# A change to a kernel

A Trainium2 kernel in raw Bass. Each change is traced through the code before it is run; then its result is given, and at the end why.

## The inputs

From the reference program:

~~~python
kernel_name = 'mk_vit_tower_d1_tok_img768_r4_7cfedf'
~~~

The reference program's inputs, by name, type and shape:

~~~text
x: float32 [64, 12, 224, 224]
L0_tok_channel_weights: float32 [12, 192]
L0_attn_w_qkv: float32 [192, 576]
L0_attn_w_proj: float32 [192, 192]
L0_attn_b_proj: float32 [192]
L0_ffn_router_w: float32 [8, 192]
L0_ffn_w1: float32 [8, 192, 768]
L0_ffn_b1: float32 [8, 768]
L0_ffn_w2: float32 [8, 768, 192]
L0_ffn_b2: float32 [8, 192]
~~~

## The kernel

This version passes the check below. Parts that the changes do not touch are left out, as marked.

~~~python
from contextlib import ExitStack
import numpy as np
import concourse.bass as bass
from concourse import mybir
ALU = mybir.AluOpType
ACT = mybir.ActivationFunctionType
F32 = mybir.dt.float32
BF16 = mybir.dt.bfloat16
I32 = mybir.dt.int32
U32 = mybir.dt.uint32
AX = mybir.AxisListType
B, C, IMG, PATCH = 64, 12, 224, 16
G = IMG // PATCH
NTOK = G * G
E = 192
HEADS, HD = 12, 16
NE, FF = 8, 768
EPS = 1e-5
IPS = 4
STEPS = B // IPS
TOK = NTOK // 2
NT = 2 * IPS
EIGHTH = PATCH * PATCH // 8
GROUPS = IPS * C // 16
NSUM = GROUPS * NTOK
U = C + 1
NF = U * (U + 1) // 2
FOFF = [sum(U - a for a in range(i)) for i in range(U)]
HV = HD + 1
NV = HEADS * HV
ATT = E + U
KA = (ATT + 1) // 2
KB = ATT - KA
RES = E + NE
ROW = E + NE + 1
T = 512
TP = T // 128
MC = FF // 128
KH = E // 2
KC = E - 128 + 1
FB = 5
TOKENS = B * NTOK
CAP = TOKENS + T
IDLE = NE * CAP
CHUNKS = 14
XSLOTS = 7
HALVES = 2
SUMS = NSUM // (CHUNKS * HALVES)
TILES_PER_STEP = 3
PRO = 4
WIDE = 2
MIDDLE = (STEPS - PRO + WIDE) * TILES_PER_STEP
TU = TP // 2
TAIL = 7
TILES = MIDDLE + TAIL * TILES_PER_STEP
# ... lines 56 to 60 left out
_C = {}
_W = 0
# ... lines 63 to 68 left out
CONSTS = _W
def constants():
    c = np.zeros((128, CONSTS), np.float32)
    def put(name, a, rows):
        o, w = _C[name]
        c[:rows, o:o + w] = np.asarray(a, np.float32).reshape(rows, w)
    put("ident", np.eye(128), 128)
    w = IPS * C
    put("mixinit", np.eye(w, 2 * w), w)
    put("spread", np.tile(np.eye(C), (1, IPS)), C)
    put("block", np.kron(np.eye(IPS), np.ones((C, C))), w)
    first = np.zeros((U, NF))
    second = np.zeros((U, NF))
    once = np.ones(NF)
    for i in range(U):
        for k in range(i, U):
            f = FOFF[i] + k - i
            first[i, f] = second[k, f] = 1
            if i == k:
                once[f] = 0.5
    put("self", np.concatenate([first * once, second], 1), U)
    put("selg", np.concatenate([first * once, second, second * once, first], 1), U)
    e00 = np.zeros((U, U))
    e00[0, 0] = 1
    put("e00", e00, U)
    wv = np.zeros((U, HEADS, HV))
    wv[0, :, HD] = 1
    put("wvinit", wv, U)
    put("iota", np.tile(np.arange(NE), (128, 1)), 128)
    put("base", np.tile(np.arange(NE) * CAP, (128, 1)), 128)
    t = np.arange(NT)
    put("ids", (t % IPS) * NTOK + (t // IPS) * TOK + np.arange(TOK)[:, None], TOK)
    put("tri", np.arange(TOK)[:, None] < np.where(np.arange(128) < TOK, np.arange(128), 0), TOK)
    pad = np.arange(TOKENS, TOKENS + T, dtype=np.int32).reshape(128, TP)
    return c, pad
STEP_ALONE = """S1 S2 P P S3 P P P P P P P P P P P S4 S5 P P P P S6.0 S6.1 S6.2 S6.3 S7.0 P P S7.1 S8.0 S8.1 S8.2 P S8.3 P
    S10 R V.0 V.1 V.2 P V.3 P P S11 P S9 Q0 Q1 P P Q2 P Q3""".split()
ORDER = [
    """S1 P P L J M2 S2 P N0 N1 N2 X0 M3 N3 P P X1 P S3 S4 P I M4 M5 P P Y N4 S5 N5""".split(),
    """M0 M1 M2 X0 S6.0 P S6.1 N0 N1 S6.2 P M3 X1 N2 P N3 P S6.3 S7.0 <A S7.1 P P S8.0 L M4 M5 J S8.1 P P P P""".split(),
    """M0 S8.2 S8.3 S10 R <A P <N4 <N5 <Y M1 M2 <I V.0 S11 N0 P X0 M3 V.1 S9 N1 V.2 N2 Q0 P V.3 X1 M4 Q1 Q2 P
       Q3 L P I P M5""".split(),
    """M0 <A <Y <N3 <N4 <N5 <J P P P M1""".split(),
]
LAST = """P S1 S2 S3 P P P P P P P P P S4 S5 P P P G0 S6.0 S6.1 S6.2 S6.3 S7.0 P S7.1 P G4 P P S8.0 S8.1 S8.2 S8.3 S10
    R V.0 V.1 V.2 P V.3 P P P S11 P G2 S9 Q0 P Q1 Q2 Q3 P G3 P P P P""".split()
TAIL_ORDER = [
    """N0 M2 X0 M3 X1 L J N1 M4 M5""".split(),
    """M0 M1 <N2 <Y M2 <N3 <N4 <N5 <I N0 N1 X0 M3 L X1 N2 J M4 I M5 <A N3 N4 N5""".split(),
    """M0 <Y <A M1 M2 X0 N0 M3 X1 N1 M4 M5 N2 L J A N3 N4 I N5 Y""".split(),
    """M0 M1""".split(),
]
PARTS = CHUNKS * HALVES
assert STEP_ALONE.count("P") == sum(o.count("P") for o in ORDER) == LAST.count("P") == PARTS
def vit_layer(nc, x, cw, w_qkv, w_proj, b_proj, router, w1, w2, b2, consts, padids, out):
    rows_d = nc.dram_tensor("rows_d", [IDLE + T, ROW], F32, kind="Internal").ap()
    b2_d = nc.dram_tensor("b2_d", [NE, 3, E], BF16, kind="Internal").ap()
    with ExitStack() as ctx:
        def sb(name, shape, dt=F32):
            return ctx.enter_context(nc.sbuf_tensor(name, shape, dt))
        def sem(name):
            return ctx.enter_context(nc.semaphore(name))
        ps = ctx.enter_context(nc.psum_tensor("ps", [128, 8, 512], F32))
# ... lines 132 to 140 left out
        b2s = sb("b2s", [NE, 3, E], BF16)
        pad = sb("pad", [128, TP, ROW])
        padi = sb("padi", [128, TP], I32)
        xbuf = sb("xbuf", [128, XSLOTS, HALVES, SUMS, EIGHTH])
# ... lines 145 to 177 left out
        sloti = sb("sloti", [TOK, 2 * NT], I32)
        rows = sb("rows", [TOK, NT, ROW])
        endi = sb("endi", [1, NE], I32)
        cons = sb("cons", [128, NE])
        pend = sb("pend", [128, NE])
        pmax = sb("pmax", [128, NE])
        pidx = sb("pidx", [128, NE], U32)
        pick = sb("pick", [128, 8])
        hotE = sb("hotE", [128, 3, NE])
        tmpE = sb("tmpE", [128, NE])
        seli = sb("seli", [1, 3, 2], I32)
        avail = sb("avail", [128, NE])
        xr = sb("xr", [128, 3, TP, ROW])
        w1a = sb("w1a", [128, 3, FF])
        w1b = sb("w1b", [KC, 3, FF])
        w2a = sb("w2a", [128, NE, MC, E])
        b2t = sb("b2t", [128, NE, E], BF16)
        xa = sb("xa", [128, 3, T])
        xb = sb("xb", [KC, 3, T])
        hid = sb("hid", [128, 3, T])
        ridx = sb("ridx", [128, 3, TP], I32)
        gmul = sb("gmul", [128, TP, NE])
        gate = sb("gate", [128, 3, TP])
        ys = sb("ys", [128, 3, TP, E])
        def part_of(t):
            flat = t.rearrange("p a b -> p (a b)") if len(t.shape) == 3 else t.rearrange("p a b c -> p (a b c)")
            used = [0]
            def view(rows, *dims):
                n = int(np.prod(dims))
                used[0] += n
                v = flat[0:rows, used[0] - n:used[0]]
                names = " ".join("abc"[:len(dims)])
                return v.rearrange(f"p ({names}) -> p {names}", **{k: d for k, d in zip("abc", dims)})
            return view
        in_hid, in_xr = part_of(hid[:]), part_of(xr[:])
        repeat = in_hid(IPS * C, IPS * C * 8)
        resT = in_hid(KH, 4, KA)
        qk = in_hid(HD, 2, HEADS, U)
        atmp = in_hid(NF, 2, NF)
        amat = in_hid(U, HEADS, U)
        afac = in_xr(NF, 2, 2 * NF).rearrange("p a (b f) -> p a b f", b=2)
        cws, cwc, rts = in_xr(C, E), in_xr(C, E), in_xr(NE, E)
        b2f = in_xr(NE, 2, E)
        gram, cwT, rtT = in_xr(C, C + IPS * C), in_xr(KH, 2, U), in_xr(KH, 2, NE)
        pos = prod[:].rearrange("p t c -> p (t c)")[:, 0:NT * NE]
        bmat = ys[0:U].rearrange("p a n e -> p (a n e)")[:, 0:HEADS * 2 * NF].rearrange("p (h f) -> p h f", h=HEADS)
        wqkv = w1a[0:KH].rearrange("p b f -> p (b f)")[:, 0:2 * 3 * E].rearrange("p (a f) -> p a f", a=2)
        def const(name, rows=128):
            o, w = _C[name]
            return cst[0:rows, o:o + w]
        d_cst, d_cw, d_w, d_b2, d_pad = sem("d_cst"), sem("d_cw"), sem("d_w"), sem("d_b2"), sem("d_pad")
        d_x = [sem(f"d_x{i}") for i in range(XSLOTS)]
        d_h1, d_scat, d_add = sem("d_h1"), sem("d_scat"), sem("d_add")
        d_rows = [sem(f"d_rows{i}") for i in range(3)]
        d_w1 = [sem(f"d_w1_{i}") for i in range(3)]
        d_w2 = sem("d_w2")
        SETUP = {
            "pool": ["zeros", "fills", "pad"],
            "dve": ["copies", "cwc", "router", "cwT", "rtT", "gram", "wide", "mix", "mixg", "b2", "amat"]
# ... lines 237 to 242 left out
        def given(engine, name, ins):
            ins.then_inc(s_set[engine], 1)
        def set_wait(eng, engine, name):
            eng.wait_ge(s_set[engine], SETUP[engine].index(name) + 1)
# ... lines 247 to 262 left out
        s_slots = sem("slots_ready")
        s_pick = sem("tile_picked")
        s_free = sem("adds_landed")
        s_idx = sem("row_numbers_kept")
        s_xt, s_xa, s_xd = sem("rows_turned"), sem("xT_by_act"), sem("xT_by_dve")
        s_h, s_hT = sem("hidden_ready"), sem("hidden_gelu")
        s_n, s_y, s_ys = sem("chunk_added"), sem("y_ready"), sem("y_scaled")
        s_gate = sem("gate_ready")
        s_avail = sem("lists_counted")
        s_waits = sem("waits_passed")
        s_ends = sem("list_ends_ready")
        NUMB, TURN, RESB = (1, 2, 0, 1), (2, 0, 1, 2), (0, 1, 2, 0)
        USES = ("M0", "M1", "M2", "X0", "M3", "X1", "M4", "M5")
        def bank(b, name):
            return 3 + (len(USES) * b + USES.index(name)) % 3
        in_tail = [False]
        at_end = [False]
        def groups(j):
            if isinstance(j, int):
                return TP if j < MIDDLE else TU
            return TU if in_tail[0] else TP
        def ybank(g, b, n):
            return 6 + n // 2 if g == TP else (0, 6, 7)[b % 3]
        def yout(g, b, n):
            return ps[:, ybank(g, b, n), (n % 2) * E:(n % 2 + 1) * E]
        def adds_before(j):
            if groups(j) == TP:
                return j * (16 * TP) + 16 * TP
            return (j - MIDDLE) * (16 * TU) + 16 * TP * (MIDDLE + 1)
        def factors(h):
            return ps[0:NF, 3 + h % FB, 0:4 * NF].rearrange("p (a b f) -> p b a f", a=2, b=2)
        now = [0, -1]
        def loads_to(ahead, each):
            return (now[0] + (now[1] + ahead) // TILES_PER_STEP) * each + each
        wv3 = const("wvinit", U).rearrange("p (h v) -> p h v", h=HEADS)
        outv = out[0:TOKENS].rearrange("(b h p) e -> b p h e", h=2, p=TOK)
        def tiles_do(eng, handlers, s=None, i=None, with_tiles=True, with_step=True, pooling=True, last=False):
            part = 0
            lists = [LAST if last else STEP_ALONE]
            if with_tiles:
                lists = TAIL_ORDER if at_end[0] else ORDER
            for b, names in enumerate(lists):
                for name in names:
                    before = name[0] == "<"
                    if name[before] in "LJMXNYAI":
                        if with_tiles and name[before] in handlers:
                            now[:] = [i, b - before]
                            handlers[name[before]](i * TILES_PER_STEP + b - before, (b - before) % 3,
                                                   *([int(name[before + 1:])] if name[before + 1:] else []))
                    elif name[0] == "P":
                        if with_step and pooling and "P" in handlers:
                            handlers["P"](s, part)
                        part += 1
                    elif with_step:
                        stage, quarter = (name.split(".") + [""])[0:2] if name[0] != "Q" else ("Q", name[1:])
                        if stage in handlers:
                            handlers[stage](s, *([int(quarter)] if quarter else []))
        def schedule(eng, handlers, before_tail=None):
            tiles_do(eng, handlers, s=0, with_tiles=False)
            with eng.Fori(1, PRO - 1) as s:
# ... lines 323 to 337 left out
        def after_first(s):
            return not isinstance(s, int) or s > 0
        def later(stage):
            return lambda s, *a: stage(s, *a) if after_first(s) else None
        def wait_first(eng, signal, value):
            eng.wait_ge(signal, value)
            eng.sem_inc(s_waits, 1)
        block = ctx.enter_context(nc.Block())
        @block.sync
        def _(sp):
            sp.dma_start(cst[:], consts).then_inc(d_cst, 16)
            def load_chunk(s, k):
                sp.dma_start(xbuf[:, k % XSLOTS].rearrange("p h n w -> p (h n w)"),
                             x[bass.ds(s * (CHUNKS * 128) + k * 128, 128)]).then_inc(d_x[k % XSLOTS], 16)
            weights = [
                (wqkv, w_qkv.rearrange("(h p) f -> p h f", p=KH)),
# ... lines 354 to 379 left out
            def P(s, p):
                k = p // HALVES + XSLOTS
                if p % HALVES == HALVES - 1 and (k < CHUNKS or steps_left[0]):
                    sp.wait_ge(s_pooled, s * PARTS + PARTS + p + 1)
                    load_chunk(s + 1 + k // CHUNKS, k % CHUNKS)
            def load_rows(j, buf, listed, first=False):
                wait_first(sp, s_pick, j + 1)
                row = sp.value_load(seli[0:1, buf, 1:2], min_val=0, max_val=IDLE)
                if not first:
                    wait_first(sp, s_xt, j * 2 - 2)
                    wait_first(sp, s_idx, j - 1)
                wait_first(sp, d_scat, listed * (32 * NT))
                sp.wait_ge(d_h1, listed * 32)
                g = groups(j)
                sp.dma_start(xr[:, buf, 0:g], rows_d[bass.ds(row, 128 * g)]
                             .rearrange("(p n) c -> p n c", n=g)).then_inc(d_rows[buf], 16)
            def load_w1(j, buf, first=False):
                e = sp.value_load(seli[0:1, buf, 0:1], min_val=0, max_val=NE - 1)
                if not first:
                    wait_first(sp, s_hT, j * MC - 2 * MC + 2)
                sp.dma_start(w1a[:, buf], w1[bass.ds(e, 1), 0:128]
                             .rearrange("b p f -> p (b f)")).then_inc(d_w1[buf], 16)
                sp.dma_start(w1b[:, buf], w1[bass.ds(e, 1), 128:128 + KC]
                             .rearrange("b p f -> p (b f)")).then_inc(d_w1[buf], 16)
            listed = [None]
            steps_left = [True]
            def L(j, b):
                load_rows(j + 2, (b + 2) % 3, listed[0])
            def J(j, b):
                load_w1(j + 2, (b + 2) % 3)
            def S10(s):
                if isinstance(s, int) and s < PRO - 1:
                    for e in range(s * NE // (PRO - 1), (s + 1) * NE // (PRO - 1)):
                        sp.dma_start(w2a[:, e].rearrange("p m f -> p (m f)"), w2[e]).then_inc(d_w2, 16)
                sp.wait_ge(s_h1, s * IPS + IPS)
                for hf in range(2):
                    sp.dma_start(outv[bass.ds(s * IPS, IPS), :, hf].rearrange("b p e -> p b e"),
                                 h1s[:, hf * IPS:(hf + 1) * IPS, 0:E]).then_inc(d_h1, 16)
            def G4(s):
                for j in range(2):
                    load_rows(j, j, PRO - 1, first=True)
                    load_w1(j, j, first=True)
# ... lines 422 to 432 left out
            for e in range(NE):
                end = sp.value_load(endi[0:1, e:e + 1], min_val=e * CAP,
                                    max_val=e * CAP + TOKENS)
                sp.dma_start(rows_d[bass.ds(end, T)].rearrange("(p n) c -> p n c", n=TP), pad[:]).then_inc(d_pad, 16)
            sp.wait_ge(d_pad, 32 + 16 * NE)
            listed[0] = STEPS
            at_end[0] = True
            for i in range(WIDE):
                tiles_do(sp, handlers, i=i + MIDDLE // TILES_PER_STEP - WIDE, with_step=False)
            in_tail[0] = True
            with sp.Fori(0, TAIL) as i:
                tiles_do(sp, handlers, i=i + MIDDLE // TILES_PER_STEP, with_step=False)
            in_tail[0] = at_end[0] = False
            sp.wait_ge(d_add, adds_before(TILES))
            for buf in range(3):
                loads = (TILES + 4 - buf) // 3
                sp.wait_ge(d_rows[buf], 16 * loads)
                sp.wait_ge(d_w1[buf], 32 * loads)
        @block.gpsimd
        def _(pool):
            pool.sem_inc(s_free, 2)
            given("pool", "zeros", nc.gpsimd.memset(pad[:], 0.0))
            nc.gpsimd.memset(phi[:, :, 0:1], 1.0)
            nc.gpsimd.memset(att[:, :, ATT - 1:ATT], 1.0)
            nc.gpsimd.memset(mask[:], 0.0)
            nc.gpsimd.memset(ones[:], 1.0)
            nc.gpsimd.memset(cwT[:, :, 0:1], 0.0)
            nc.gpsimd.memset(b2t[:], 0.0)
            given("pool", "fills", nc.gpsimd.memset(rstd1[:], 1.0))
            pool.wait_ge(d_w, 16 * 7)
            set_wait(pool, "pool", "zeros")
            given("pool", "pad", nc.gpsimd.tensor_copy(pad[:, :, ROW - 1:ROW].bitcast(I32), padi[:].unsqueeze(2)))
            def Q(s, q):
                if q == 0:
                    wait_first(pool, s_norm, s * 4 + 4)
                    wait_first(pool, s_slots, s + 1)
                for t in (2 * q, 2 * q + 1):
                    for k in range(2):
                        pool.indirect_dma_start(
                            rows_d, bass.IndirectOffsetOnAxis(ap=sloti[:, k * NT + t:k * NT + t + 1], axis=0),
                            rows[:, t, :], None).then_inc(d_scat, 16)
            def A(j, b):
                g = groups(j)
                pool.wait_ge(d_add, adds_before(j))
                pool.sem_inc(s_free, 1)
                pool.wait_ge(s_idx, j + 1)
                wait_first(pool, s_ys, j * TP + 2 * TP)
                for n in range(g):
                    pool.indirect_dma_start(
                        out, bass.IndirectOffsetOnAxis(ap=ridx[:, b, n:n + 1], axis=0),
                        ys[:, b, n, :], None, compute_op=ALU.add).then_inc(d_add, 16)
            def G0(s):
                wait_first(pool, d_pad, 32)
                for n in range(TP):
                    pool.indirect_dma_start(
                        out, bass.IndirectOffsetOnAxis(ap=padi[:, n:n + 1], axis=0),
                        pad[:, n, 0:E], None, compute_op=ALU.add).then_inc(d_add, 16)
            schedule(pool, {"Q": Q, "A": A, "G0": G0})
        @block.scalar
        def _(act):
# ... lines 493 to 506 left out
            def S3(s):
                act.wait_ge(s_g, s + 1)
                copy(gts[:].rearrange("p i f -> p (i f)"), ps[0:U, 0, 0:IPS * NF]).then_inc(s_gts, 1)
                act.wait_ge(s_phT, s + 1)
                copy(phiT[:].rearrange("p (a b) -> p a b", a=2), ps[0:NF, 1:3, 0:IPS * TOK]).then_inc(s_phTs, 1)
            def S4(s):
                act.wait_ge(s_gw, s + 1)
                copy(gws[:].rearrange("p (a b) v -> p a (b v)", a=2), ps[0:NF, 0:2, 0:2 * NV]).then_inc(s_gws, 1)
            def S5(s):
                act.wait_ge(s_u, s + 1)
                hh = HEADS // 2
                w = hh * IPS * HV
                copy(us[:, 0:hh].rearrange("p h i v -> p (h i v)"), ps[0:NF, 2, 0:w])
                copy(us[:, hh:HEADS].rearrange("p h i v -> p (h i v)"), ps[0:NF, 0, 0:w]).then_inc(s_us, 1)
            def S7(s, g):
                act.wait_ge(s_turn, s * 4 + 2 * g + 1)
                copy(attA[:, g * IPS * TOK:(g + 1) * IPS * TOK],
                     ps[0:KA, TURN[2 * g], 0:IPS * TOK]).then_inc(s_tA, 1)
            def S8(s, q):
                if q == 0:
                    if after_first(s):
                        act.wait_ge(d_h1, s * 32)
                act.wait_ge(s_res, s * 4 + q + 1)
                copy(h1s[:, 2 * q:2 * q + 2, :],
                     ps[0:TOK, RESB[q], 0:2 * RES].rearrange("p (a r) -> p a r", a=2)).then_inc(s_h1, 1)
            def V(s, q):
                if q == 0:
                    act.wait_ge(s_gap, s + 1)
                    nc.scalar.activation(th[:], gap[:], ACT.Tanh, scale=0.5).then_inc(s_th, 1)
                    if after_first(s):
                        act.wait_ge(d_scat, s * (32 * NT))
                for t in (2 * q, 2 * q + 1):
                    last = nc.scalar.activation(rows[:, t, 0:E], h1s[:, t, 0:E], ACT.Identity,
                                                bias=shift2[:, t:t + 1], scale=rstd2[:, t:t + 1])
                last.then_inc(s_norm, 1)
            def M(j, b, m):
                act.wait_ge(s_h, j * MC + m + 1)
                act.wait_ge(s_n, j * MC + m + 1)
                g = groups(j)
                nc.scalar.activation(hid[:, m % 3, 0:128 * g], ps[:, bank(b, f"M{m}"), 0:128 * g],
                                     ACT.Gelu).then_inc(s_hT, 1)
            def X(j, b, q):
                if q == 1:
                    return
                nb = (b + 1) % 3
                g = groups(j + 1)
                act.wait_ge(s_xt, j * 2 + 3)
                copy(xa[:, nb, 0:128 * g], ps[:, bank(b, "X0"), 0:128 * g]).then_inc(s_xa, 1)
            def Y(j, b):
                act.wait_ge(s_gate, j + 1)
                act.wait_ge(s_free, j + 1)
                g = groups(j)
                for i in range(g):
                    if i == 0 and g == TP:
                        act.wait_ge(s_y, j + 1)
                    elif i == g - 2:
                        act.wait_ge(s_n, j * MC + MC + 3)
                    nc.scalar.activation(ys[:, b, i, :], yout(g, b, i), ACT.Copy,
                                         scale=gate[:, b, i:i + 1]).then_inc(s_ys, TP // g)
            def G2(s):
                now[:] = [0, -1]
                X(-1, -1, 0)
            def G3(s):
                now[:] = [0, 0]
                M(0, 0, 0)
                M(0, 0, 1)
            set_wait(act, "pe", "bmat")
            given("act", "bmat", copy(bmat.rearrange("p (a b) f -> p a (b f)", b=2), ps[0:U, 0:6, 0:4 * NF]))
            for h in range(HEADS):
                set_wait(act, "pe", f"factors{h}")
                if h >= 2:
                    set_wait(act, "dve", f"score{h - 2}")
                given("act", f"factors{h}", copy(afac[:, h % 2], factors(h)[:, 1]))
                if h == 1:
                    S3(0)
                elif h == 7:
                    S4(0)
            schedule(act, {"S3": later(S3), "S4": later(S4), "S5": S5, "S7": S7, "S8": S8, "V": V, "M": M,
                           "X": X, "Y": Y, "G2": G2, "G3": G3})
        @block.tensor
        def _(pe):
            mm = nc.tensor.matmul
            ident = const("ident")
            pe.sem_inc(s_n, 3)
            def turn(dst, src):
                n = src.shape[0]
                return nc.tensor.transpose(dst, src, ident[0:n, 0:n])
            set_wait(pe, "dve", "router")
            for hf in range(2):
                cols = slice(hf * KH, (hf + 1) * KH)
                turn(ps[0:KH, 0, hf * C:(hf + 1) * C], cwc[:, cols])
                last = turn(ps[0:KH, 0, 64 + hf * NE:64 + (hf + 1) * NE], rts[:, cols])
            given("pe", "turned", last)
            set_wait(pe, "pool", "fills")
            set_wait(pe, "dve", "cwT")
            for hf in range(2):
                last = mm(ps[0:C, 2, 0:C], cwT[:, hf, 1:U], cwT[:, hf, 1:U], start=hf == 0, stop=hf == 1)
            given("pe", "gram", last)
            set_wait(pe, "dve", "gram")
# ... lines 606 to 642 left out
            def S1(s):
                pe.wait_ge(s_pooled, s * PARTS + PARTS)
                for hf in range(2):
                    for g in range(GROUPS):
                        o = g * NTOK + hf * TOK
                        last = mm(ps[0:TOK, 1, hf * 96:(hf + 1) * 96], red[:, o:o + TOK], mixg[:, g],
                                  start=g == 0, stop=g == GROUPS - 1)
                last.then_inc(s_mix, 1)
            def S3(s):
                pe.wait_ge(s_phi, s + 1)
                for i in range(IPS):
                    for hf in range(2):
                        t = hf * IPS + i
                        last = mm(ps[0:U, 0, i * NF:(i + 1) * NF], phi[:, t, 0:U], phi[:, t, :],
                                  start=hf == 0, stop=hf == 1)
                last.then_inc(s_g, 1)
                for t in range(NT):
                    last = turn(ps[0:NF, 1 + t // IPS, (t % IPS) * TOK:(t % IPS + 1) * TOK], phi[:, t, :])
                last.then_inc(s_phT, 1)
            def S4(s):
                pe.wait_ge(s_gts, s + 1)
                pe.wait_ge(s_phTs, s + 1)
                for i in range(IPS):
                    last = mm(ps[0:NF, i // 2, (i % 2) * NV:(i % 2 + 1) * NV], gts[:, i, :],
                              const("wvinit", U), start=True, stop=True)
                last.then_inc(s_gw, 1)
            def S5(s):
                pe.wait_ge(s_gws, s + 1)
                for h in range(HEADS):
                    w = IPS * HV
                    bank, o = (2, h) if h < HEADS // 2 else (0, h - HEADS // 2)
                    last = mm(ps[0:NF, bank, o * w:(o + 1) * w].rearrange("p (i v) -> p i v", i=IPS),
                              score[:, h, :], gws[:, :, h * HV:(h + 1) * HV], start=True, stop=True)
                last.then_inc(s_u, 1)
            def S6(s, q):
                if q == 0:
                    pe.wait_ge(s_us, s + 1)
                elif q == 3:
                    pe.wait_ge(s_att, s * 4 + 1)
                for t in (2 * q, 2 * q + 1):
                    last = mm(ps[0:TOK, NUMB[q], (t % 2) * NV:(t % 2 + 1) * NV],
                              phiT[:, t * TOK:(t + 1) * TOK], us[:, :, t % IPS, :], start=True, stop=True)
                    if t % 2:
                        last.then_inc(s_num, 1)
            def S7(s, g):
                for c in range(2):
                    k, w, o = 2 * g + c, (KA, KB)[c], (0, KA)[c]
                    pe.wait_ge(s_att, s * 4 + (2, 3, 4, 4)[k])
                    if k == 3:
                        pe.wait_ge(s_tA, s * 2 + 1)
                    for i in range(IPS):
                        last = turn(ps[0:w, TURN[k], i * TOK:(i + 1) * TOK], att[:, g * IPS + i, o:o + w])
                    last.then_inc(s_turn, 1)
            def S8(s, q):
                pe.wait_ge(s_tA, s * 2 + (1, 2, 2, 2)[q])
                pe.wait_ge(s_tB, s * 2 + (1, 1, 2, 2)[q])
                if q == 3:
                    pe.wait_ge(s_h1, s * 4 + 1)
                for t in (2 * q, 2 * q + 1):
                    o = ps[0:TOK, RESB[q], (t % 2) * RES:(t % 2 + 1) * RES]
                    mm(o, attA[:, t * TOK:(t + 1) * TOK], resA[:], start=True, stop=False)
                    last = mm(o, attB[:, t * TOK:(t + 1) * TOK], resB[:], start=False, stop=True)
                last.then_inc(s_res, 1)
            def S9(s):
                pe.wait_ge(s_mask, s + 1)
                w = (NT + 1) * NE
                mm(ps[:, 2, 0:w], tri[:], mask[:], start=True, stop=False)
                for k in range(1, NT + 1):
                    last = mm(ps[:, 2, k * NE:w], ones[0:TOK], mask[:, 0:w - k * NE], start=False, stop=k == NT)
                last.then_inc(s_rank, 1)
            def M(j, b, m):
                if m == 0:
                    pe.wait_ge(d_w1[b % 3], loads_to(0, 32))
                    pe.wait_ge(s_xa, j + 1)
                    pe.wait_ge(s_xd, j + 1)
                elif m == 4:
                    pe.wait_ge(s_xa, j + 2)
                else:
                    pe.wait_ge(s_hT, j * MC + {1: 1, 2: 2, 3: 4, 5: 6}[m])
                g = groups(j)
                cols = slice(m * 128, (m + 1) * 128)
                o = ps[:, bank(b, f"M{m}"), 0:128 * g]
                mm(o, w1a[:, b, cols], xa[:, b, 0:128 * g], start=True, stop=False)
                mm(o, w1b[:, b, cols], xb[:, b, 0:128 * g], start=False, stop=True).then_inc(s_h, 1)
            def X(j, b, q, first=False):
                nb = (b + 1) % 3
                if q == 0:
                    pe.wait_ge(d_rows[nb], loads_to(1, 16))
                if not first:
                    pe.wait_ge(s_hT, j * MC + (3, 5)[q])
                lo, hi = ((0, 128), (128, ROW - 1))[q]
                for n in range(groups(j + 1)):
                    last = turn(ps[0:hi - lo, bank(b, f"X{q}"), n * 128:(n + 1) * 128], xr[:, nb, n, lo:hi])
                last.then_inc(s_xt, 1)
            expert = {}
            def N(j, b, m):
                if m == 0:
                    expert[b % 3] = pe.value_load(seli[0:1, b % 3, 0:1], min_val=0, max_val=NE - 1)
                w = w2a[:, bass.ds(expert[b % 3], 1), m, :].rearrange("p a f -> p (a f)")
                pe.wait_ge(s_hT, j * MC + m + 3)
                g = groups(j)
                for n in range(g):
                    cols = slice(n * 128, (n + 1) * 128)
                    if m == 0 and n % 2 == 0:
                        pe.wait_ge(s_ys, j * TP + (n + 2 if g == TP else 0))
                        mm(ps[:, ybank(g, b, n), 0:2 * E].rearrange("p (a e) -> p a e", a=2), ones[:],
                           b2t[:, bass.ds(expert[b % 3], 1), :].to_broadcast([128, 2, E]), start=True, stop=False)
                    last = mm(yout(g, b, n), hid[:, m % 3, cols], w, start=False,
                              stop=m == MC - 1 and n % 2 == 1)
                    if m == MC - 1 and n == 1 and g == TP:
                        last.then_inc(s_y, 1)
                last.then_inc(s_n, 1)
            def G2(s):
                now[:] = [0, -1]
                X(-1, -1, 0, first=True)
                X(-1, -1, 1, first=True)
            def G3(s):
                pe.wait_ge(d_w2, 16 * NE)
                pe.wait_ge(d_b2, 32)
                now[:] = [0, 0]
                M(0, 0, 0)
                M(0, 0, 1)
            set_wait(pe, "dve", "amat")
            for h in range(HEADS):
                last = mm(ps[0:U, h // 2, (h % 2) * 2 * NF:(h % 2 + 1) * 2 * NF], amat[:, h, :],
                          const("self", U), start=True, stop=True)
            given("pe", "bmat", last)
# ... lines 770 to 788 left out
        def _(dve):
            V = nc.vector
# ... lines 791 to 793 left out
            def mark(ins, kind="step"):
                pos_[kind] += 1
                return ins.then_inc(own_sem[kind], 1)
            def own(i, kind="step", alone=False):
                wait = wait_first if alone else type(dve).wait_ge
                wait(dve, own_sem[kind], i * links[kind] + pos_[kind])
            def bc(ap, n):
                return ap.unsqueeze(len(ap.shape)).to_broadcast(list(ap.shape) + [n])
            def P(s, p, first=False):
                k, h = p // HALVES, p % HALVES
                if p == 0 and not first:
                    dve.wait_ge(s_mix, s + 1)
                if h == 0:
                    dve.wait_ge(d_x[k % XSLOTS], (s + 1) * (16 * CHUNKS // XSLOTS) + 16 * (k // XSLOTS) + 16)
                V.tensor_reduce(red[:, p * SUMS:(p + 1) * SUMS], xbuf[:, k % XSLOTS, h], AX.X,
                                ALU.add).then_inc(s_pooled, 1)
            n_set = [0]
            n_early = [0]
            def link(ins):
                n_set[0] += 1
                ins.then_inc(s_dvs, 1)
                dve.wait_ge(s_dvs, n_set[0])
            pooled = iter(range(PARTS))
            def pool_first(n):
                for _ in range(n):
                    P(-1, next(pooled), first=True)
            dve.wait_ge(d_cst, 16)
            V.tensor_copy(repeat.rearrange("p (k u) -> p k u", u=8),
                          const("ident", IPS * C)[:, 0:IPS * C].unsqueeze(2).to_broadcast([IPS * C, IPS * C, 8]))
            V.memset(xb[KC - 1:KC], 1.0)
            V.tensor_copy(base[:], const("base"))
            V.tensor_copy(cons[:], const("base"))
            V.tensor_copy(ids[:], const("ids", TOK))
            given("dve", "copies", V.tensor_copy(tri[:], const("tri", TOK)))
            dve.wait_ge(d_cw, 32)
            link(V.tensor_reduce(small[:, 0:1], cws[:], AX.X, ALU.add))
            link(V.tensor_scalar(small[:, 1:2], small[:, 0:1], -1.0 / E, None, ALU.mult))
            given("dve", "cwc", V.tensor_scalar(cwc[:], cws[:], small[:, 1:2], None, ALU.add))
            link(V.tensor_reduce(smallr[:, 0:1], rts[:], AX.X, ALU.add))
            link(V.tensor_scalar(smallr[:, 1:2], smallr[:, 0:1], -1.0 / E, None, ALU.mult))
            given("dve", "router", V.tensor_scalar(rts[:], rts[:], smallr[:, 1:2], None, ALU.add))
            pool_first(1)
            set_wait(dve, "pe", "turned")
            given("dve", "cwT", V.tensor_copy(cwT[:, :, 1:U], ps[0:KH, 0, 0:2 * C].rearrange("p (a c) -> p a c", a=2)))
            given("dve", "rtT", V.tensor_copy(rtT[:], ps[0:KH, 0, 64:64 + 2 * NE].rearrange("p (a c) -> p a c", a=2)))
            pool_first(1)
            set_wait(dve, "pe", "gram")
            given("dve", "gram", V.tensor_scalar(gram[:, 0:C], ps[0:C, 2, 0:C], 1.0 / E, None, ALU.mult))
            set_wait(dve, "pe", "wide")
            given("dve", "wide", V.tensor_copy(gram[:, C:C + IPS * C], ps[0:C, 2, 64:64 + IPS * C]))
# ... lines 844 to 857 left out
            def inverse_root(s, y, v):
                mark(V.tensor_scalar(y.bitcast(I32), v.bitcast(I32), -0.5, float(0x5f3759df), ALU.mult, ALU.add))
                own(s)
                for _ in range(3):
                    mark(V.tensor_tensor(newton[:, 0], y, y, ALU.mult))
                    own(s)
                    mark(V.scalar_tensor_tensor(out=newton[:, 1], in0=newton[:, 0], scalar=-0.5, in1=v,
                                                op0=ALU.mult, op1=ALU.mult))
                    own(s)
                    mark(V.scalar_tensor_tensor(out=y, in0=newton[:, 1], scalar=1.5, in1=y,
                                                op0=ALU.add, op1=ALU.mult))
                    own(s)
# ... lines 870 to 890 left out
            def S6(s, q):
                dve.wait_ge(s_num, s * 4 + q + 1)
                num = ps[0:TOK, NUMB[q], 0:2 * NV].rearrange("p (a h v) -> p a h v", a=2, h=HEADS)
                if q:
                    dve.wait_ge(s_att, s * 4 + q)
                mark(V.reciprocal(rden[:].unsqueeze(3), num[:, :, :, HD:HV]))
                own(s)
                V.tensor_tensor(att[:, 2 * q:2 * q + 2, 0:E].rearrange("p a (h d) -> p a h d", h=HEADS),
                                num[:, :, :, 0:HD], bc(rden[:], HD), ALU.mult).then_inc(s_att, 1)
            def S7(s, g):
                dve.wait_ge(s_turn, s * 4 + 2 * g + 2)
                V.tensor_copy(attB[:, g * IPS * TOK:(g + 1) * IPS * TOK],
                              ps[0:KB, TURN[2 * g + 1], 0:IPS * TOK]).then_inc(s_tB, 1)
            def S8(s, q):
                dve.wait_ge(s_h1, s * 4 + q + 1)
                for t in (2 * q, 2 * q + 1):
                    V.bn_stats(stats[:, t, :], h1s[:, t, 0:E])
                    last = V.max(top[:, t, :], h1s[:, t, E:RES])
                mark(last)
# ... lines 910 to 925 left out
            def R(s):
                inverse_root(s, rstd2[:], var2[:])
                V.scalar_tensor_tensor(out=shift2[:].unsqueeze(2), in0=mv[:, :, 0:1], scalar=-1.0,
                                       in1=rstd2[:].unsqueeze(2), op0=ALU.mult, op1=ALU.mult)
                V.tensor_tensor(gap[:], gap[:], rstd2[:], ALU.mult).then_inc(s_gap, 1)
# ... lines 931 to 960 left out
            def count_rows(n):
                V.tensor_copy(avail[:], base[:]).then_inc(s_avail, 1)
                wait_first(dve, s_avail, n)
            primed = []
            def S1(s):
                pos_["step"] = 0
                if primed:
                    count_rows(s - PRO + 2)
            def L(j, b):
                nb = (b + 2) % 3
                pos_["pick"] = 0
                def then(ins, alone=False):
                    mark(ins, "pick")
                    own(j + 2, "pick", alone)
# ... lines 975 to 977 left out
                V.tensor_copy(pick[:, 0:1], pidx[:, 0:1])
                then(V.tensor_scalar(pick[:, 1:2], pmax[:, 0:1], 0.0, None, ALU.is_le))
                then(V.tensor_scalar(hotE[:, nb], const("iota"), pick[:, 0:1], None, ALU.is_equal))
                then(V.tensor_tensor(tmpE[:], hotE[:, nb], cons[:], ALU.mult))
                V.tensor_reduce(pick[:, 2:3], tmpE[:], AX.X, ALU.add)
                then(V.scalar_tensor_tensor(out=cons[:], in0=hotE[:, nb], scalar=float(128 * groups(j + 2)), in1=cons[:],
                                            op0=ALU.mult, op1=ALU.add))
                then(V.tensor_scalar(pick[:, 3:4], pick[:, 2:3], -1.0, float(IDLE), ALU.mult, ALU.add))
                then(V.scalar_tensor_tensor(out=pick[:, 4:5], in0=pick[:, 3:4], scalar=pick[:, 1:2],
                                            in1=pick[:, 2:3], op0=ALU.mult, op1=ALU.add))
                V.tensor_copy(seli[0:1, nb, 0:1], pick[0:1, 0:1])
                V.tensor_copy(seli[0:1, nb, 1:2], pick[0:1, 4:5]).then_inc(s_pick, 1)
                assert pos_["pick"] == links["pick"], pos_
            def X(j, b, q, first=False):
                nb = (b + 1) % 3
                g = groups(j + 1)
                if q == 0:
                    dve.wait_ge(d_rows[nb], loads_to(1, 16))
                    if not first:
                        dve.wait_ge(s_gate, j + 1)
                    mark(V.tensor_tensor(gmul[:, 0:g], xr[:, nb, 0:g, E:E + NE],
                                         hotE[:, nb].unsqueeze(1).to_broadcast([128, g, NE]), ALU.mult), "gate")
                    pos_["gate"] = 1
                    own(j + 1, "gate")
                    V.tensor_reduce(gate[:, nb, 0:g], gmul[:, 0:g], AX.X, ALU.add).then_inc(s_gate, 1)
                else:
                    dve.wait_ge(s_xt, j * 2 + 4)
                    V.tensor_copy(xb[0:KC - 1, nb, 0:128 * g],
                                  ps[0:KC - 1, bank(b, "X1"), 0:128 * g]).then_inc(s_xd, 1)
            def I(j, b):
                nb = (b + 1) % 3
                dve.wait_ge(s_free, j + 2)
                g = groups(j + 1)
                V.tensor_copy(ridx[:, nb, 0:g].unsqueeze(2),
                              xr[:, nb, 0:g, ROW - 1:ROW].bitcast(I32)).then_inc(s_idx, 1)
            def G0(s):
                count_rows(1)
                L(-2, -2)
                L(-1, -1)
            def G2(s):
                now[:] = [0, -1]
                primed.append(True)
                X(-1, -1, 0, first=True)
                X(-1, -1, 1)
                I(-1, -1)
            def list_ends():
                V.tensor_copy(endi[:], base[0:1, :]).then_inc(s_ends, 1)
                count_rows(STEPS - PRO + 2)
# ... lines 1026 to 1033 left out
            for h in range(HEADS):
                if h in (2, 4, 6, 8, 10):
                    for _ in range(3 if h == 2 else 1):
                        P(0, n_early[0])
                        n_early[0] += 1
# ... lines 1039 to 1043 left out
            set_wait(dve, "dve", f"score{HEADS - 1}")
            given("dve", "score", V.tensor_scalar(score[0:1, :, 0:1], score[0:1, :, 0:1], 0.5, None, ALU.add))
            def P_left(s, p):
                if after_first(s) or p >= n_early[0]:
                    P(s, p)
            schedule(dve, {"P": P_left, "S1": later(S1), "S2": later(S2), "S6": S6, "S7": S7, "S8": S8, "S10": S10, "R": R,
                           "S11": S11, "S9": S9, "L": L, "X": X, "I": I, "G0": G0, "G2": G2},
                     before_tail=list_ends)
    return nc
_INS = ["x", "L0_tok_channel_weights", "L0_attn_w_qkv", "L0_attn_w_proj", "L0_attn_b_proj", "L0_ffn_router_w",
        "L0_ffn_w1", "L0_ffn_w2", "L0_ffn_b2"]
def kernel(**inputs):
    import concourse.bacc as bacc
    from concourse.bass_utils import run_bass_kernel_spmd as run
    nc = bacc.Bacc("TRN2", target_bir_lowering=False, num_devices=1)
    arrays, args = {}, []
    def give(name, a):
        arrays[name] = np.ascontiguousarray(a)
        args.append(nc.dram_tensor(name, arrays[name].shape, mybir.dt.from_np(arrays[name].dtype),
                                   kind="ExternalInput").ap())
    for name in _INS:
        a = np.asarray(inputs[name])
        if name == "L0_ffn_w1":
            a = np.concatenate([a, np.asarray(inputs["L0_ffn_b1"])[:, None]], 1)
        elif name == "L0_ffn_w2":
            a = a.reshape(NE, MC, 128, E).transpose(0, 2, 1, 3).reshape(NE, 128, MC * E)
        elif name == "x":
            a = a.reshape(STEPS, GROUPS, 16, G, 8, 2, G, PATCH).transpose(0, 2, 4, 1, 3, 6, 5, 7)
            a = a.reshape(STEPS, 128, CHUNKS, HALVES * SUMS * EIGHTH).transpose(0, 2, 1, 3)
            a = a.reshape(STEPS * CHUNKS * 128, HALVES * SUMS * EIGHTH)
        give(name, a)
    for name, a in zip(("consts", "padids"), constants()):
        give(name, a)
    args.append(nc.dram_tensor("result", (TOKENS + T, E), F32, kind="ExternalOutput").ap())
    vit_layer(nc, *args)
    got = run(nc, [arrays], core_ids=[0]).results[0]["result"]
    return got[:TOKENS].reshape(B, NTOK, E)
~~~

## The check

Each version is built for the chip and then run in the instruction-level simulator with its race detector on. The run must end, and the outputs must be finite and agree with the reference within bounds. A version can fail by a data race, a semaphore race, a deadlock, NaN or inf, wrong values, a read of memory that it has not written, or a refusal by the build. The simulator fills memory that was never written with NaN and refuses most reads of bytes that still belong to an earlier tile.

## Change 1, to the kernel above

~~~diff
--- before.py
+++ after.py
@@ -37,7 +37,8 @@
 TP = T // 128
 MC = FF // 128
 KH = E // 2
-KC = E - 128 + 1
+KC = E - 128
+W1W = FF + FF // 2 + MC
 FB = 5
 TOKENS = B * NTOK
 CAP = TOKENS + T
@@ -188,12 +189,11 @@
         seli = sb("seli", [1, 3, 2], I32)
         avail = sb("avail", [128, NE])
         xr = sb("xr", [128, 3, TP, ROW])
-        w1a = sb("w1a", [128, 3, FF])
-        w1b = sb("w1b", [KC, 3, FF])
+        w1r = sb("w1r", [128, 3, W1W])
         w2a = sb("w2a", [128, NE, MC, E])
         b2t = sb("b2t", [128, NE, E], BF16)
         xa = sb("xa", [128, 3, T])
-        xb = sb("xb", [KC, 3, T])
+        xb = sb("xb", [128, 3, T])
         hid = sb("hid", [128, 3, T])
         ridx = sb("ridx", [128, 3, TP], I32)
         gmul = sb("gmul", [128, TP, NE])
@@ -221,7 +221,7 @@
         gram, cwT, rtT = in_xr(C, C + IPS * C), in_xr(KH, 2, U), in_xr(KH, 2, NE)
         pos = prod[:].rearrange("p t c -> p (t c)")[:, 0:NT * NE]
         bmat = ys[0:U].rearrange("p a n e -> p (a n e)")[:, 0:HEADS * 2 * NF].rearrange("p (h f) -> p h f", h=HEADS)
-        wqkv = w1a[0:KH].rearrange("p b f -> p (b f)")[:, 0:2 * 3 * E].rearrange("p (a f) -> p a f", a=2)
+        wqkv = w1r[0:KH].rearrange("p b f -> p (b f)")[:, 0:2 * 3 * E].rearrange("p (a f) -> p a f", a=2)
         def const(name, rows=128):
             o, w = _C[name]
             return cst[0:rows, o:o + w]
@@ -272,7 +272,7 @@
         s_waits = sem("waits_passed")
         s_ends = sem("list_ends_ready")
         NUMB, TURN, RESB = (1, 2, 0, 1), (2, 0, 1, 2), (0, 1, 2, 0)
-        USES = ("M0", "M1", "M2", "X0", "M3", "X1", "M4", "M5")
+        USES = ("M0", "M1", "M2", "M3", "X0", "X1", "M4", "M5")
         def bank(b, name):
             return 3 + (len(USES) * b + USES.index(name)) % 3
         in_tail = [False]
@@ -397,9 +397,7 @@
                 e = sp.value_load(seli[0:1, buf, 0:1], min_val=0, max_val=NE - 1)
                 if not first:
                     wait_first(sp, s_hT, j * MC - 2 * MC + 2)
-                sp.dma_start(w1a[:, buf], w1[bass.ds(e, 1), 0:128]
-                             .rearrange("b p f -> p (b f)")).then_inc(d_w1[buf], 16)
-                sp.dma_start(w1b[:, buf], w1[bass.ds(e, 1), 128:128 + KC]
+                sp.dma_start(w1r[:, buf], w1[bass.ds(e, 1)]
                              .rearrange("b p f -> p (b f)")).then_inc(d_w1[buf], 16)
             listed = [None]
             steps_left = [True]
@@ -447,7 +445,7 @@
             for buf in range(3):
                 loads = (TILES + 4 - buf) // 3
                 sp.wait_ge(d_rows[buf], 16 * loads)
-                sp.wait_ge(d_w1[buf], 32 * loads)
+                sp.wait_ge(d_w1[buf], 16 * loads)
         @block.gpsimd
         def _(pool):
             pool.sem_inc(s_free, 2)
@@ -544,14 +542,15 @@
                 act.wait_ge(s_n, j * MC + m + 1)
                 g = groups(j)
                 nc.scalar.activation(hid[:, m % 3, 0:128 * g], ps[:, bank(b, f"M{m}"), 0:128 * g],
-                                     ACT.Gelu).then_inc(s_hT, 1)
+                                     ACT.Gelu, bias=w1r[:, b, W1W - MC + m:W1W - MC + m + 1]).then_inc(s_hT, 1)
             def X(j, b, q):
-                if q == 1:
-                    return
                 nb = (b + 1) % 3
                 g = groups(j + 1)
-                act.wait_ge(s_xt, j * 2 + 3)
-                copy(xa[:, nb, 0:128 * g], ps[:, bank(b, "X0"), 0:128 * g]).then_inc(s_xa, 1)
+                act.wait_ge(s_xt, j * 2 + q + 3)
+                if q == 0:
+                    copy(xa[:, nb, 0:128 * g], ps[:, bank(b, "X0"), 0:128 * g]).then_inc(s_xa, 1)
+                else:
+                    copy(xb[KC:128, nb, 0:128 * g], ps[KC:128, bank(b, "X1"), 0:128 * g]).then_inc(s_xa, 1)
             def Y(j, b):
                 act.wait_ge(s_gate, j + 1)
                 act.wait_ge(s_free, j + 1)
@@ -566,6 +565,7 @@
             def G2(s):
                 now[:] = [0, -1]
                 X(-1, -1, 0)
+                X(-1, -1, 1)
             def G3(s):
                 now[:] = [0, 0]
                 M(0, 0, 0)
@@ -711,28 +711,32 @@
                     last = mm(ps[:, 2, k * NE:w], ones[0:TOK], mask[:, 0:w - k * NE], start=False, stop=k == NT)
                 last.then_inc(s_rank, 1)
             def M(j, b, m):
-                if m == 0:
-                    pe.wait_ge(d_w1[b % 3], loads_to(0, 32))
-                    pe.wait_ge(s_xa, j + 1)
-                    pe.wait_ge(s_xd, j + 1)
-                elif m == 4:
-                    pe.wait_ge(s_xa, j + 2)
-                else:
-                    pe.wait_ge(s_hT, j * MC + {1: 1, 2: 2, 3: 4, 5: 6}[m])
+                if m % 2:
+                    return
                 g = groups(j)
-                cols = slice(m * 128, (m + 1) * 128)
-                o = ps[:, bank(b, f"M{m}"), 0:128 * g]
-                mm(o, w1a[:, b, cols], xa[:, b, 0:128 * g], start=True, stop=False)
-                mm(o, w1b[:, b, cols], xb[:, b, 0:128 * g], start=False, stop=True).then_inc(s_h, 1)
+                for c in (m, m + 1):
+                    if c == 0:
+                        pe.wait_ge(d_w1[b % 3], loads_to(0, 16))
+                        pe.wait_ge(s_xa, j * 2 + 2)
+                        pe.wait_ge(s_xd, j + 1)
+                    elif c == 5:
+                        pe.wait_ge(s_xa, j * 2 + 3)
+                    else:
+                        pe.wait_ge(s_hT, j * MC + {1: 1, 2: 2, 3: 3, 4: 6}[c])
+                    mm(ps[:, bank(b, f"M{c}"), 0:128 * g], w1r[:, b, c * 128:(c + 1) * 128], xa[:, b, 0:128 * g],
+                       start=True, stop=False)
+                for c in (m, m + 1):
+                    rows_of = slice(c % 2 * KC, (c % 2 + 1) * KC)
+                    mm(ps[:, bank(b, f"M{c}"), 0:128 * g], w1r[rows_of, b, FF + m * 64:FF + (m + 2) * 64],
+                       xb[rows_of, b, 0:128 * g], start=False, stop=True).then_inc(s_h, 1)
             def X(j, b, q, first=False):
                 nb = (b + 1) % 3
                 if q == 0:
                     pe.wait_ge(d_rows[nb], loads_to(1, 16))
                 if not first:
-                    pe.wait_ge(s_hT, j * MC + (3, 5)[q])
-                lo, hi = ((0, 128), (128, ROW - 1))[q]
+                    pe.wait_ge(s_hT, j * MC + (4, 5)[q])
                 for n in range(groups(j + 1)):
-                    last = turn(ps[0:hi - lo, bank(b, f"X{q}"), n * 128:(n + 1) * 128], xr[:, nb, n, lo:hi])
+                    last = turn(ps[:, bank(b, f"X{q}"), n * 128:(n + 1) * 128], xr[:, nb, n, q * KC:q * KC + 128])
                 last.then_inc(s_xt, 1)
             expert = {}
             def N(j, b, m):
@@ -820,7 +824,6 @@
             dve.wait_ge(d_cst, 16)
             V.tensor_copy(repeat.rearrange("p (k u) -> p k u", u=8),
                           const("ident", IPS * C)[:, 0:IPS * C].unsqueeze(2).to_broadcast([IPS * C, IPS * C, 8]))
-            V.memset(xb[KC - 1:KC], 1.0)
             V.tensor_copy(base[:], const("base"))
             V.tensor_copy(cons[:], const("base"))
             V.tensor_copy(ids[:], const("ids", TOK))
@@ -1001,9 +1004,8 @@
                     own(j + 1, "gate")
                     V.tensor_reduce(gate[:, nb, 0:g], gmul[:, 0:g], AX.X, ALU.add).then_inc(s_gate, 1)
                 else:
-                    dve.wait_ge(s_xt, j * 2 + 4)
-                    V.tensor_copy(xb[0:KC - 1, nb, 0:128 * g],
-                                  ps[0:KC - 1, bank(b, "X1"), 0:128 * g]).then_inc(s_xd, 1)
+                    dve.wait_ge(s_xa, j * 2 + 4)
+                    V.tensor_copy(xb[0:KC, nb, 0:128 * g], xb[KC:128, nb, 0:128 * g]).then_inc(s_xd, 1)
             def I(j, b):
                 nb = (b + 1) % 3
                 dve.wait_ge(s_free, j + 2)
@@ -1064,7 +1066,9 @@
     for name in _INS:
         a = np.asarray(inputs[name])
         if name == "L0_ffn_w1":
-            a = np.concatenate([a, np.asarray(inputs["L0_ffn_b1"])[:, None]], 1)
+            side = a[:, 128:].reshape(NE, KC, MC // 2, 2, 128).transpose(0, 3, 1, 2, 4).reshape(NE, 128, FF // 2)
+            bias = np.asarray(inputs["L0_ffn_b1"]).reshape(NE, MC, 128).transpose(0, 2, 1)
+            a = np.concatenate([a[:, 0:128], side, bias], 2)
         elif name == "L0_ffn_w2":
             a = a.reshape(NE, MC, 128, E).transpose(0, 2, 1, 3).reshape(NE, 128, MC * E)
         elif name == "x":
~~~

### Trace

Step 1. The diff in order.
- Constants: KC 65→64, W1W = 768+384+6 = 1158.
- SBUF: w1a and w1b become w1r [128,3,1158]; xb gets 128 partitions; wqkv moves to w1r.
- USES: M3 and X0 swap, so banks 3..5 rotate differently.
- SP: one w1 load per tile; final wait 16*loads.
- ACT: Gelu takes a bias from w1r; X q=1 now copies to xb[64:128] and increments s_xa; G2 calls both.
- PE: M acts only for even m and issues two chunks; X waits (4,5) and transposes 128 columns.
- DVE: xb memset gone; X1 copies xb[64:128] to xb[0:64] after s_xa.
- Host: w1 repacked. ORDER and TAIL_ORDER are untouched.

Step 2. Host layout. `side` puts parity*64+k on rows and pair*128+col on columns. PE reads `FF + m * 64:FF + (m + 2) * 64` on rows c%2*64: m=4 gives 1024..1152, rows 64..127 for c=5. That matches chunk 5. Bias column 1152+m holds b1[m*128+p], the output partition of chunk m. The values match.

Step 3. Rows of xb. X q=1 transposes columns 64..191, so partitions 64..127 hold 128..191, copied straight by ACT and then down by DVE. Every row that PE reads is written, hence the removed memset of row 64 leaves nothing unwritten. DVE's copy starts at partitions 64 and 0, one SBUF input, so the two-input quadrant hazard does not arise.

Step 4. Offsets of the semaphores. `pe.sem_inc(s_n, 3)` is printed. The initial value of s_hT is left out. N0(j) waits s_hT ≥ 6j+3 and reads hid written by Gelu 6j+1, so for the passing code the initial value is at most 2; load_w1's `j * MC - 2 * MC + 2` fits exactly 2. Take 2.

Step 5. Bank reuse with the new USES, three uses back. M0 after X1(j-1): s_xa ≥ 2j+2, right. M1 after M4(j-1): 6j+1. M2 after M5(j-1): 6j+2. M3 after M0(j): 6j+3. X0 after M1: 6j+4. X1 after M2: 6j+5. M4 after M3: 6j+6. M5 after X0: s_xa ≥ 2j+3. All are sufficient. For j=0, M2 uses bank 5 last held by X0(-1), whose copy precedes the s_xa ≥ 2 met at M0. No bank conflict here.

Step 6. Weights. One load adds 16; PE waits loads_to(0,16), for tile j=3i+b the value 16(i+1). ACT's bias read follows s_h, which follows that wait. Reload waits for all Gelus of tile j-3, so bias reads are covered too. wqkv now lies within the first buffer, 1152 of 1158 columns; its old region also included the first buffer, and the loads sit in G4 far after setup.

Step 7. xb reuse. ACT's write for tile j+1 follows s_xt, hence PE's matmuls of tile j-2 (matmuls complete in program order); DVE's follows s_xa after it. PE's M0 waits both s_xa and s_xd. Ordered.

Step 8. Row tiles. The two K=64 matmuls sit on rows 0 and 64 but write the banks of c and c+1, which always differ. Two row tiles never meet in one bank without a Gelu between.

Step 9. Does issuing M(m+1) at the place of M(m) still permit progress? In ORDER list 0 PE's M2 pair needs Gelu M0(j), and that Gelu waits s_n ≥ 6j+1, which means 3+6(j-1)+4: N3(j-1) done. List 3 has `M0 <A <Y <N3 <N4 <N5`, before the next step's M2. Fine. List 1: N3 of the previous tile is in list 0, before. Fine. List 2: `M0 ... <N4 <N5 <Y M1 M2`, N3 of tile b=1 is in list 1. Fine. The M4 pair needs Gelu M3 (needs N0(j)) and the X0 copy; in all three lists N0 and X0 precede M4. The middle progresses.

Step 10. Same question for TAIL_ORDER. List 1 reads `M0 M1 <N2 <Y M2 <N3 <N4 <N5`. It runs when at_end is set; SP prints `i=i + MIDDLE // TILES_PER_STEP - WIDE`, i=12, so the first is tile j=37 (PE's schedule call is left out, but it must walk the same order). PE runs: M0 pair of 37, then N2(36), then `M2` of 37, with N3(36) behind it.

Step 11. Follow it. M0 pair: c=1 waits s_hT ≥ 223, i.e. Gelu 221 = M4(36), which needs N1(36); N1 is in list 0. Passes. N2(36) makes s_n = 3+216+3 = 222. Gelu M5(36) waits s_n ≥ 216+6 = 222, passes, s_hT = 2+222 = 224. PE's M2 handler: c=2 waits s_hT ≥ 224, passes; c=3 waits s_hT ≥ 222+3 = 225, which only Gelu M0(37) can give.

Step 12. ACT's next item is Gelu M0(37): `act.wait_ge(s_n, j * MC + m + 1)` = 223. s_n is 222; the 223rd comes from N3(36), after the M2 handler in PE's in-order stream. PE waits for ACT and ACT for PE. Before the change, M2 waited only 224 and M3 stood later, past `<N3`. Nothing else increments s_n or s_hT in the printed code. A smaller initial s_hT would only make it worse. The wait cannot be dodged, since M3 shares M0's bank and the Gelu needs hid slot 0, still read by N3(36).

Step 13. Rest of the tail. List 0 `N0 M2`: list 2 holds `N3 N4 I N5` of its own... corrected: N3(2) stands in list 2 after M4, so before the next list 0. List 2's M2 follows list 1's N3. Only list 1 closes the circle.

Step 14. Weighing. Layout, bank waits and buffer reuse hold. The circle at tile 37 depends on fixed per-engine order, so it occurs on every schedule; no earlier race was found. The forecast is that the run stalls in the tail, with PE at chunk 3's wait and ACT at the Gelu of chunk 0.

Verdict before the run: it deadlocks (chance of passing: 4 in 100).

### Result

The version deadlocked.

~~~text
DeadlockException: Deadlock detected!
simulate(): machine quiescent with 20 timeline(s) still parked — deadlock:
  Core 0: ACT waits for PE, PE waits for ACT.
  The program has branches, so an instruction said to be still to come may never run.
  Core 0: ACT is stuck at I-2581 (Activation, kernel.py:544): chunk_added (Sem162) is 222 and must be >= 223. PE I-4607 (Matmult, kernel.py:754) would add 1, but comes 7 instructions after I-4594, where PE is stuck; 50 more instructions would add to it.
  Core 0: PE is stuck at I-4594 (Matmult, kernel.py:726): hidden_gelu (Sem161) is 224 and must be >= 225. ACT I-2581 (Activation, kernel.py:544) would add 1, but ACT is stuck at it; 49 more instructions would add to it.
  Core 0: DVE is stuck at I-7355 (TensorCopy, kernel.py:1008): xT_by_act (Sem158) is 76 and must be >= 78. ACT I-2597 (TensorCopy, kernel.py:551) would add 1, b
~~~

## Trying a fix

Steps 10 to 12 found this circle. PE I-4594 is chunk 3 of tile 37, waiting for hidden_gelu 225; ACT I-2581 is Gelu M0(37), waiting for chunk_added 223; PE I-4607 is N3(36). Moving `<N3` before `M2` supplies that count while preserving paired issue.

~~~diff
--- before.py
+++ after.py
@@ -116,5 +116,5 @@
 TAIL_ORDER = [
     """N0 M2 X0 M3 X1 L J N1 M4 M5""".split(),
-    """M0 M1 <N2 <Y M2 <N3 <N4 <N5 <I N0 N1 X0 M3 L X1 N2 J M4 I M5 <A N3 N4 N5""".split(),
+    """M0 M1 <N2 <Y <N3 M2 <N4 <N5 <I N0 N1 X0 M3 L X1 N2 J M4 I M5 <A N3 N4 N5""".split(),
     """M0 <Y <A M1 M2 X0 N0 M3 X1 N1 M4 M5 N2 L J A N3 N4 I N5 Y""".split(),
     """M0 M1""".split(),
~~~

N3(36) needs only Gelu M3(36), already earlier on ACT, and brings chunk_added to 223. Gelu M0(37) can then bring hidden_gelu to 225 for chunk 3. ACT still sees M0, M1, Y, M2, and only PE has N, so no other printed stream moves. The other tail lists keep N3 of the previous tile ahead of the M2 pair. The remaining risk is a race or wrong value in the tail that the stall hid. Chance of passing: 88 in 100.

The patched version passed the check.

The pass confirms that the moved `<N3` ends the circle, and no race or wrong value showed behind it in the simulator; the patched version was not run on a chip. It cures the fault and keeps the paired issue. It gives up chunk 2's place ahead of N3 of the previous tile in that list. The forecast's "only PE has N" rests partly on the left-out handler tables of SP and PE.

## Why change 1 failed

Each engine takes its stream in order, so no wait may depend, directly or through the waits of other engines, on an increment that is queued behind it on its own engine. The order lists and the handlers' waits set this. Before the change the item `M2` in this list issued chunk 2 alone, and chunk 3 came at `M3`, after `<N3`. By the Trainium skill's page on TensorE, PE reorders only weight loads and matmuls stay in program order, so a chip would hang too (not run).

The trace in hindsight. The forecast of the trace was right, and steps 11 and 12 decided it. Recounted: MIDDLE = 42, so i=12 and list 1 give j=37, and Gelu M4(36) is number 221. Step 4 inferred the initial s_hT of 2 because its increment is left out; the reported value bears it out. Step 10 assumed that PE's left-out schedule walks the same list, which PE's position in the message supports. Step 6's remark that G4 comes far after setup rested on left-out lines; the patched version's pass shows no race there in the simulator. That only one list closes the circle, as step 13 said, fits the one-line repair.

To carry over. When a handler is merged so that later chunks issue at an earlier place in a fixed order, recheck every order list, the tail's as well: follow the merged chunk's wait, through the other engines' waits too, and see that it does not lead to an increment that still stands behind it on the same engine.
